# A change to a kernel

A Trainium2 kernel in raw Bass for eight cores. Each change is traced through the code before it is run; then its result is given, and at the end why.

## The inputs

From the reference program:

~~~python
kernel_name = 'mk_seq_postln_d1_jaxref_1024_2c7802'
~~~

The reference program's inputs, by name, type and shape, before any split over the cores:

~~~text
L0_attn_src: float32 [32, 2048, 1024]
L0_attn_ln1_g: float32 [1024]
L0_attn_ln1_b: float32 [1024]
L0_attn_ln2_g: float32 [1024]
L0_attn_ln2_b: float32 [1024]
L0_attn_W1: float32 [1024, 4096]
L0_attn_b1: float32 [4096]
L0_attn_W2: float32 [4096, 1024]
L0_attn_b2: float32 [1024]
L0_ffn_routing_token: float32 [1024]
L0_ffn_gamma_light: float32 [1024]
L0_ffn_w1_light: float32 [1024, 512]
L0_ffn_b1_light: float32 [512]
L0_ffn_w2_light: float32 [512, 1024]
L0_ffn_b2_light: float32 [1024]
L0_ffn_gamma_heavy: float32 [1024]
L0_ffn_w1_heavy: float32 [1024, 4096]
L0_ffn_b1_heavy: float32 [4096]
L0_ffn_w2_heavy: float32 [4096, 1024]
L0_ffn_b2_heavy: float32 [1024]
~~~

## The kernel

This version passes the check below. Parts that the changes do not touch are left out, as marked.

~~~python
import numpy as np
from contextlib import ExitStack
import concourse.bass as bass
import concourse.mybir as mybir
import ml_dtypes
F32 = mybir.dt.float32
F32R = mybir.dt.float32r
BF16 = mybir.dt.bfloat16
I32 = mybir.dt.int32
AF = mybir.ActivationFunctionType
ALU = mybir.AluOpType
AX = mybir.AxisListType
R, S, D, H = 4, 2048, 1024, 16
DFF, LH = 4096, 512
NB_A = R * S // 512
# ... lines 16 to 24 left out
VW = 65
# ... lines 26 to 30 left out
        self.sem = es.enter_context(nc.semaphore(name))
# ... lines 32 to 35 left out
    def mark(self, *key, by=1):
        self.n += by
        self.counts[key] = self.n
        return self.sem
    def also(self, *key):
        self.counts[key] = self.n
    def at(self, *key):
        return self.counts[key] if self.known else 1
# ... lines 44 to 64 left out
def unit_at(k):
    return divmod(k - 4, 5) if 4 <= k < 44 else None
# ... lines 67 to 72 left out
OUT_ORDER = ((4, 5, 6, 7, 0, 1, 2, 3), (0, 1, 2, 3, 4, 5, 6, 7))
# ... lines 74 to 90 left out
def emit(counts):
    nc = bass.Bass("TRN2", target_bir_lowering=False, dynamic_dma_scratch_size=8192)
    es = ExitStack()
    def sig(name):
        return Sig(nc, es, name, counts)
    def din(name, shape):
        return nc.dram_tensor(name, shape, F32, kind="ExternalInput").ap()
    x_in = din("x", [R, S, D]).rearrange("r s d -> (r s) d")
    xt_d = din("xt", [128, 8, R * S])
    out_d = nc.dram_tensor("out", [R, S, D], F32, kind="ExternalOutput").ap().rearrange("r s d -> (r s) d")
    W1d, W2d = din("W1", [32 * 128, D]), din("W2", [32 * 128, D])
    w1ld, w2ld = din("w1l", [4 * 128, D]), din("w2l", [4 * 128, D])
    w1hd, w2hd = din("w1h", [32 * 128, D]), din("w2h", [32 * 128, D])
    ln1_g, ln1_b, ln2_g, ln2_b, b2d, rtd = (
        din(n, [D]) for n in ("ln1_g", "ln1_b", "ln2_g", "ln2_b", "b2", "rt"))
    b2ld, b2hd = din("b2l", [1, D]), din("b2h", [1, D])
    b1c_d, b1lc_d, b1hc_d = din("b1c", [128, 32]), din("b1lc", [128, 4]), din("b1hc", [128, 32])
    g1c_d, o1c_d, glc_d, ghc_d = (din(n, [128, 8]) for n in ("g1c", "o1c", "glc", "ghc"))
    def scratch(name, shape, dtype):
        return nc.dram_tensor(name, shape, dtype, kind="Internal").ap()
    W1b, W2b = scratch("W1b", [32 * 128, D], BF16), scratch("W2b", [32 * 128, D], BF16)
    w1lb, w2lb = scratch("w1lb", [4 * 128, D], BF16), scratch("w2lb", [4 * 128, D], BF16)
    w1hb, w2hb = scratch("w1hb", [32 * 128, D], BF16), scratch("w2hb", [32 * 128, D], BF16)
# ... lines 114 to 117 left out
    later = np.where(kk >= qq, np.float32(BIG), np.float32(0.0))
    earlier = np.where(kk <= qq, np.float32(BIG), np.float32(0.0))
    bf = ml_dtypes.bfloat16
    mk_d = nc.inline_tensor(np.concatenate([later, later, earlier, earlier], 1).astype(bf), "mk_c").ap()
    idf_d = nc.inline_tensor(np.eye(128, dtype=np.float32), "idf_c").ap()
    idb_d = nc.inline_tensor(np.eye(128, dtype=np.float32).astype(bf), "idb_c").ap()
    ones_d = nc.inline_tensor(np.ones((128, 128), np.float32), "ones_c").ap()
    sel = np.zeros((2, 256), np.float32)
    sel[0, 0:128] = 1.0
    sel[1, 128:256] = 1.0
    sel_d = nc.inline_tensor(sel.astype(bf), "sel_c").ap()
    tri_d = nc.inline_tensor((qq < kk).astype(bf), "tri_c").ap()
    nsh_d = nc.inline_tensor(np.tile(np.array([[-SHIFT, EPS_LN]], np.float32), (128, 1)), "nsh_c").ap()
    tok = np.zeros((128, 32), np.float32)
    tok[:, 0::2] = np.arange(16)[None, :]
    tok[:, 1::2] = np.arange(128)[:, None]
    tok_d = nc.inline_tensor(tok.astype(bf), "tok_c").ap()
    iota_d = nc.inline_tensor(np.arange(1024, dtype=np.float32), "iota_c").ap()
    off = [SBASE]
    def sba(name, shape, dtype, at=None):
        per = int(np.prod(shape[1:])) * mybir.dt.size(dtype)
        if at is None:
            at = off[0]
            off[0] = at + ((per + 31) // 32) * 32
        return nc.alloc_sbuf_tensor_at(name, shape, dtype, offset=at).ap()
    X = sba("X", [128, 12 * D], F32)
    XTA = sba("XTA", [128, 8 * 1024], F32R)
    V = sba("V", [128, 8 * H * VW], BF16)
# ... lines 146 to 148 left out
    JK = sba("JK", [128, 1024], BF16, at=l_at)
# ... lines 150 to 154 left out
    XS = sba("XS", [128, 4 * D], F32, at=h_at)
    YT = sba("YT", [128, 8 * 512], BF16, at=h_at + 8 * 1024)
    W = sba("W", [128, NW * 1024], BF16)
    G1, O1, G2, O2, RT = (sba(n, [128, D], F32) for n in ("G1", "O1", "G2", "O2", "RT"))
    NBF = sba("NBF", [128, 4 * D], BF16)
    TMP = sba("TMP", [128, 256], F32)
    B2X = sba("B2X", [128, D], F32, at=h_at)
    RB = sba("RB", [128, 1024], F32)
    IDF, IDB = sba("IDF", [128, 128], F32), sba("IDB", [128, 128], BF16)
    ONES = sba("ONES", [128, 128], F32)
    SEL = sba("SEL", [2, 256], BF16)
    B2T = sba("B2T", [2, D], BF16)
    MK = sba("MK", [128, 512], BF16)
    TRI = sba("TRI", [128, 128], BF16)
    TOK = sba("TOK", [128, 32], BF16)
    NSH = sba("NSH", [128, 2], F32)
    B1C, B1HC, B1LC = sba("B1C", [128, 32], F32), sba("B1HC", [128, 32], F32), sba("B1LC", [128, 4], F32)
    G1C, O1C, GLC, GHC = (sba(n, [128, 8], F32) for n in ("G1C", "O1C", "GLC", "GHC"))
    SC = sba("SC", [128, R * 16], F32)
# ... lines 174 to 183 left out
    BNS, AGG, RS, NBI = {}, {}, {}, {}
    for kind in ("ln1", "ln2", "ln3", "ln4"):
        BNS[kind] = sba("BNS" + kind, [128, 4 * 12], F32)
        AGG[kind] = sba("AGG" + kind, [128, 8], F32)
        RS[kind] = sba("RS" + kind, [128, 4], F32)
        NBI[kind] = sba("NBI" + kind, [128, 4], F32)
    N2, SC2, BI2 = sba("N2", [128, 4], F32), sba("SC2", [128, 4], F32), sba("BI2", [128, 4], F32)
    assert off[0] <= 229344, f"sbuf layout overflow: {off[0]}"
    PS = es.enter_context(nc.psum_tensor("ps", [128, 8, 512], F32))
    d_first, d_const, d_b2x, d_ln2, d_rows = (sig(n) for n in ("d_first", "d_const", "d_b2x", "d_ln2", "d_rows"))
# ... lines 194 to 201 left out
    d_zg = [sig(f"d_zg{i}") for i in range(8)]
    d_score, d_rb, d_iota = sig("d_score"), sig("d_rb"), sig("d_iota")
    landings = (d_first, d_const, d_b2x, d_ln2, d_rows, *d_f, *d_wst, d_wlc, d_whc, *d_w, *d_x, *d_xt, *d_xs, *d_xa, *d_yn, *d_z,
                *d_out, *d_yg, *d_zg, *d_os, d_score, d_rb, d_iota)
    totals = counts.setdefault("totals", {})
    p_s, p_pv, p_h, p_y, p_lh, p_ly, p_t, p_r, p_l = (
        sig(n) for n in ("p_s", "p_pv", "p_h", "p_y", "p_lh", "p_ly", "p_t", "p_r", "p_l"))
    v_add, v_sub, v_x1, v_y2, v_oh, v_l, v_wc = (
        sig(n) for n in ("v_add", "v_sub", "v_x1", "v_y2", "v_oh", "v_l", "v_wc"))
    v_set, v_mask, v_rcp, v_tmp, v_relu, v_y, v_z, v_bn, v_ag, v_ln, v_t, v_dot, v_rt, v_rank = (
        sig(n) for n in ("v_set", "v_mask", "v_rcp", "v_tmp", "v_relu", "v_y", "v_z", "v_bn", "v_ag", "v_ln",
                         "v_t", "v_dot", "v_rt", "v_rank"))
    s_exp, s_act, s_lg, s_nb, s_ap, s_rs, s_rt, s_v = (
        sig(n) for n in ("s_exp", "s_act", "s_lg", "s_nb", "s_ap", "s_rs", "s_rt", "s_v"))
    freed = counts.setdefault("freed", {})
    users = [None] * 8
    sems = {s.name: s.sem for s in (v_tmp, v_relu, v_y, v_z, v_t, v_rt, v_l, s_exp, s_act, s_lg, s_rt)}
# ... lines 219 to 226 left out
    stages = (RB, ST1, RT, G2, O2)
    stage_of = [n % NSTG if n < 55 else (2, 0, 1)[(n - 55) % 3] for n in range(64)]
    stage_old = [max([m for m in range(n) if stage_of[m] == stage_of[n]], default=None) for n in range(64)]
    wseq = []
# ... lines 231 to 237 stand in the diff
        wseq += [("y", s, dh, 2 * fb + j) for dh in range(2) for fb in OUT_ORDER[dh] for j in range(2)]
    wpos = {key: n for n, key in enumerate(wseq)}
# ... lines 240 to 242 left out
    def w_wait(te, key):
        n = wpos[key]
        if n < 64:
            te.wait_ge(v_wc.sem, v_wc.at(n))
# ... lines 247 to 268 left out
    def xtile(b, i, c0=0, c1=D):
        return X[:, xslot(b, i) * D + c0:xslot(b, i) * D + c1]
    def x0_tiles(b):
        return [g for g in range(4 * b + 2 if b else 0, 4 * b + 6) if g < R * 16]
    def light(s):
        return s - 1 if 1 <= s <= NB_A else None
# ... lines 275 to 281 stand in the diff
    def rank_ticks(s):
        if s == 20:
# ... lines 284 to 293 left out
    def sync_program(se):
        for dst, src in ((NSH, nsh_d), (MK, mk_d)):
            se.dma_start(out=dst[:], in_=src).then_inc(d_first.mark("all", by=16), 16)
        for g in range(6):
            sync_first_x(se, g)
        for dst, src in ((IDB, idb_d), (ONES, ones_d), (SEL, sel_d), (TRI, tri_d), (TOK, tok_d),
                         (B1C, b1c_d), (B1HC, b1hc_d), (B1LC, b1lc_d), (G1C, g1c_d), (O1C, o1c_d),
                         (GLC, glc_d), (GHC, ghc_d), (IDF, idf_d)):
            se.dma_start(out=dst[:], in_=src).then_inc(d_const.mark("small", by=16), 16)
        for dst, src in ((B2X, b2d), (O1, ln1_b), (G1, ln1_g)):
            se.dma_start(out=dst[:], in_=src.partition_broadcast(128)).then_inc(d_b2x.mark("all", by=16), 16)
# ... lines 305 to 310 left out
        for i in landings:
            se.wait_ge(i.sem, totals.get(i.name, 1))
    def sync_first_x(se, g):
        se.dma_start(out=X[:, g * D:(g + 1) * D], in_=x_in[g * 128:(g + 1) * 128, :]).then_inc(
            d_x[g].mark(g // 4, by=16), 16)
    def sync_fetch(se, n):
        if stage_old[n] is not None:
            se.wait_ge(v_wc.sem, v_wc.at(stage_old[n]))
        i = stage_of[n]
        se.dma_start(out=stages[i][:], in_=w_home(wseq[n])[0]).then_inc(d_f[i].mark(n, by=16), 16)
# ... lines 321 to 334 left out
    def sync_weight(se, key):
# ... lines 336 to 340 left out
        if key[0] == "h":
            s, k = key[1:]
            f = hidden_at(k)
            src = (W1b if s < NB_A else w1hb)[f * 128:(f + 1) * 128, :]
            if s == NB_A and k == 0:
                se.wait_ge(d_whc.sem, d_whc.at(15))
        elif key[0] == "lh":
            if key[1] == 0 and key[2] == 0:
                se.wait_ge(d_wlc.sem, d_wlc.at("all"))
            src = w1lb[key[2] * 128:(key[2] + 1) * 128, :]
        elif key[0] == "lo":
            n2 = key[2] * 2 + key[3]
            src = w2lb[n2 * 128:(n2 + 1) * 128, :]
        else:
            s, dh, f2 = key[1:]
            n2 = dh * 16 + f2
            src = (W2b if s < NB_A else w2hb)[n2 * 128:(n2 + 1) * 128, :]
# ... lines 358 to 371 left out
    def sync_step(se, s):
        lb = light(s)
        if s == 0:
            sync_first_step(se)
        for k in range(64):
# ... lines 377 to 393 left out
                    se.wait_ge(s_nb.sem, s_nb.at("ln3", lb, i))
                    se.dma_start(out=yn_d[g // 16][(g % 16) * 128:(g % 16 + 1) * 128, :],
                                 in_=NBF[:, i * D:(i + 1) * D]).then_inc(d_yn[i].mark(lb, by=16), 16)
            if k == 42 and lb is not None:
                for i in range(4):
                    g = 4 * lb + i
                    se.wait_ge(v_z.sem, v_z.at(lb, 1, i))
                    se.dma_start(out=z_d[g // 16][(g % 16) * 128:(g % 16 + 1) * 128, :], in_=xtile(lb, i)).then_inc(
                        d_z[i].mark(lb, by=16), 16)
            if k == 54 and lb is not None:
                for i in range(4):
                    g = 4 * lb + i
                    se.wait_ge(s_ap.sem, s_ap.at("ln4", lb, i))
                    se.dma_start(out=out_d[g * 128:(g + 1) * 128, :], in_=xtile(lb, i)).then_inc(
                        d_out[i].mark(lb, by=16), 16)
            if k == 60 and 3 <= s + 2 < NB_A:
                for i in range(4):
                    g = 4 * (s + 2) + i
                    se.wait_ge(d_out[i].sem, d_out[i].at(s - 1))
                    se.dma_start(out=xtile(s + 2, i), in_=x_in[g * 128:(g + 1) * 128, :]).then_inc(
                        d_x[g % 12].mark(s + 2, by=16), 16)
            if s == 0:
# ... lines 416 to 422 stand in the diff
                    for dh in range(2):
                        for f2 in range(2):
# ... lines 425 to 428 left out
        if s + 2 < NB_A:
            se.wait_ge(p_y.sem, p_y.at(s, 1, "w", 7))
            for g in x0_tiles(s + 2):
                i = g - 4 * (s + 2) - 2
                se.dma_start(out=XS[:, i * D:(i + 1) * D], in_=x_in[g * 128:(g + 1) * 128, :]).then_inc(
                    d_xs[i].mark(s + 2, by=16), 16)
    def gpsimd_cast(ge, dst, src, n, sg, key):
        ge.dma_start(out=dst[n * 512:(n + 1) * 512, :], in_=src[n * 512:(n + 1) * 512, :]).then_inc(
            sg.mark(key, by=16), 16)
    def gpsimd_program(ge):
        for p in range(8):
            gpsimd_turned(ge, 0, p)
        for p in range(8):
            gpsimd_turned(ge, 1, p)
        ge.dma_start(out=B2T[0:1, :], in_=b2ld).then_inc(d_rows.mark("rows", by=16), 16)
        ge.dma_start(out=B2T[1:2, :], in_=b2hd).then_inc(d_rows.mark("rows", by=16), 16)
        gpsimd_cast(ge, w1lb, w1ld, 0, d_wlc, "a")
        gpsimd_cast(ge, w2lb, w2ld, 0, d_wlc, "all")
        for s in range(NSTEP):
            gpsimd_step(ge, s)
        gpsimd_scatter(ge, NSTEP - 1)
    def gpsimd_turned(ge, b, p):
        if b >= 1:
            ge.wait_ge(p_s.sem, p_s.at(b - 1, p, 4))
# ... lines 453 to 459 left out
    def gpsimd_scatter(ge, s):
        for i in range(4):
            r, k = (s - NB_A) // 2, 4 * ((s - NB_A) % 2) + i
            if s + 1 < NSTEP:
                ge.wait_ge(p_h.sem, p_h.at(s + 1, 8 + 3 * i))
            ge.wait_ge(v_l.sem, v_l.at(r, "idxg"))
            ge.wait_ge(d_out[i].sem, d_out[i].at(NB_A - 1))
            ge.wait_ge(s_ap.sem, s_ap.at("ln4", s, i))
            ge.indirect_dma_start(
                out=out_d, out_offset=bass.IndirectOffsetOnAxis(ap=IDXG[:, r * 8 + k:r * 8 + k + 1], axis=0),
                in_=xtile(s, i), in_offset=None).then_inc(d_os[i].mark(s, by=16), 16)
    def gpsimd_step(ge, s):
        lb = light(s)
        if lb is not None:
            for i in range(4):
                g = 4 * lb + i
                ge.wait_ge(v_y2.sem, v_y2.at(lb, i))
                ge.dma_start(out=xtile(lb, i), in_=x_in[g * 128:(g + 1) * 128, :], accum_op=ALU.add).then_inc(
                    d_xa[i].mark(lb, by=16), 16)
        if 1 <= s <= 8:
            for n in (2 * s - 2, 2 * s - 1):
                gpsimd_cast(ge, w1hb if n < 8 else w2hb, w1hd if n < 8 else w2hd, n % 8, d_whc, n)
        if s + 2 < NB_A:
            for p in range(8):
                gpsimd_turned(ge, s + 2, p)
# ... lines 485 to 488 left out
    def gpsimd_gather(ge, b, lb):
        r, k0 = (b - NB_A) // 2, 4 * ((b - NB_A) % 2)
        ge.wait_ge(v_l.sem, v_l.at(r, "idx"))
        old = b - 3
        for i in range(4):
            if (b - NB_A) % 2 == 0:
                ge.wait_ge(d_yn[i].sem, d_yn[i].at(4 * r + 3))
                ge.wait_ge(d_z[i].sem, d_z[i].at(4 * r + 3))
            if lb is not None:
                ge.wait_ge(p_t.sem, p_t.at("y", lb, 3))
                ge.wait_ge(d_yn[i].sem, d_yn[i].at(lb))
# ... lines 500 to 522 left out
    banks = counts.setdefault("banks", {})
    def tensor_fill(te, kind, b, f):
        bk = t_bank()
        key = (kind, b, f)
        banks[key] = bk
# ... lines 528 to 530 left out
                    te.wait_ge(s_nb.sem, s_nb.at("ln3", b, i))
# ... lines 532 to 544 left out
    def tensor_unit(te, b, p, u):
        b0 = s_bank(b, p, u)
        unit = attention_units(b)[u]
        if u == 0:
            te.wait_ge(d_xt[p].sem, d_xt[p].at(b))
        take(te, ("s", b, p, u), b0, b0 + 1)
        for kt, q0, nq, c in unit:
            ks = (4 * b + kt) % 8
            qs = (4 * b + q0) % 8
            for h in range(2):
                i = te.matmul(PS[:, b0 + h, c:c + nq * 128],
                              XTA[h * 64:h * 64 + 64, p * 1024 + ks * 128:p * 1024 + ks * 128 + 128],
                              XTA[h * 64:h * 64 + 64, p * 1024 + qs * 128:p * 1024 + (qs + nq) * 128],
                              start=True, stop=True, tile_position=(h * 64, 0))
        i.then_inc(p_s.mark(b, p, u), 1)
    def key_tiles(b, q):
        return [kt for kt in range(q - 2, q + 3) if p_column(b, kt, q) is not None]
    def tensor_pv(te, b, p, q):
# ... lines 563 to 572 left out
        for h in range(2):
            kts = key_tiles(b, q)
            for kt in kts:
# ... lines 576 to 578 left out
                o0 = ((q % 2) * 2 + h) * VW
                i = te.matmul(PS[:, 6, o0:o0 + VW], P[:, at:at + 128], V[:, v0:v0 + VW],
                              start=(kt == kts[0]), stop=(kt == kts[-1]))
        if q % 2:
            i.then_inc(p_pv.mark(b, p, half), 1)
    def tensor_att(te, b, k):
        if sums_at(k):
            tensor_pv(te, b, *sums_at(k))
        if unit_at(k):
            tensor_unit(te, b, *unit_at(k))
    def tensor_hidden(te, s, k):
        bk = f_bank()
        banks["h", s, k] = bk
        w_wait(te, ("h", s, k))
        if k == 0:
            te.wait_ge(v_t.sem, v_t.at("x1", s, 3))
        take(te, ("h", s, k), bk)
        wt = w_tile(("h", s, k))
# ... lines 597 to 600 left out
    def tensor_out(te, s, dh, n, tt):
        key = ("y", s, dh, tt)
        fb = OUT_ORDER[dh][n]
# ... lines 604 to 606 left out
        bk = banks[key]
        if tt == 0:
            w_wait(te, ("y", s, dh, 2 * fb))
            w_wait(te, ("y", s, dh, 2 * fb + 1))
            if dh == 0:
                te.wait_ge(s_act.sem, s_act.at(s, tick_of(4 * fb + 3)))
                if s < NB_A:
                    te.wait_ge(v_relu.sem, v_relu.at(s, tick_of(4 * fb + 2)))
        if n == 0 and s >= NB_A:
            te.matmul(PS[:, bk, :], SEL[0:2, 128:256], B2T[0:2, dh * 512:dh * 512 + 512], start=True, stop=False)
        for fs in range(4 * fb, 4 * fb + 4):
            wt = w_tile(("y", s, dh, fs // 2))
            i = te.matmul(PS[:, bk, :], HT[:, fs * 512 + tt * 128:fs * 512 + tt * 128 + 128],
                          wt[:, (fs % 2) * 512:(fs % 2) * 512 + 512],
                          start=(n == 0 and fs == 4 * fb and s < NB_A), stop=(n == 7 and fs == 4 * fb + 3))
            if tt == 3 and fs % 2:
                i.then_inc(p_y.mark(s, dh, "w", fs // 2), 1)
                if n == 7 and fs == 4 * fb + 3:
                    p_y.also(s, dh, 3)
        if n == 7 and tt < 3:
            i.then_inc(p_y.mark(s, dh, tt), 1)
    def tensor_light_hidden(te, b):
        te.wait_ge(v_t.sem, v_t.at("y", b, 3))
        for f in range(4):
            bk = f_bank()
# ... lines 632 to 634 left out
            wt = w_tile(("lh", b, f))
            for ds in range(8):
                i = te.matmul(PS[:, bk, :], wt[:, ds * 128:ds * 128 + 128], YT[:, ds * 512:ds * 512 + 512],
                              start=(ds == 0), stop=(ds == 7))
            i.then_inc(p_lh.mark(b, f), 1)
    def tensor_light_out(te, b):
        te.wait_ge(s_lg.sem, s_lg.at(b, 3))
        te.wait_ge(d_rows.sem, d_rows.at("rows"))
        for dh in range(2):
            w_wait(te, ("lo", b, dh, 0))
            w_wait(te, ("lo", b, dh, 1))
            for tt in range(4):
                bk = f_bank()
                banks["ly", b, dh, tt] = bk
                take(te, ("ly", b, dh, tt), bk)
                te.matmul(PS[:, bk, :], SEL[0:2, 0:128], B2T[0:2, dh * 512:dh * 512 + 512], start=True, stop=False)
                for fs in range(4):
                    wt = w_tile(("lo", b, dh, fs // 2))
                    i = te.matmul(PS[:, bk, :], HTL[:, fs * 512 + tt * 128:fs * 512 + tt * 128 + 128],
                                  wt[:, (fs % 2) * 512:(fs % 2) * 512 + 512], start=False, stop=(fs == 3))
                    if tt == 3 and fs % 2:
                        i.then_inc(p_ly.mark(b, dh, "w", fs // 2), 1)
                        if fs == 3:
                            p_ly.also(b, dh, 3)
                if tt < 3:
                    i.then_inc(p_ly.mark(b, dh, tt), 1)
    def tensor_route(te, s, k):
        for r, part, i in ROUTE.get((s, k), ()):
            if part == "b":
                te.wait_ge(v_dot.sem, v_dot.at(4 * r + 3, 3))
                bk = t_bank()
                banks["in", r] = bk
                take(te, ("in", r), bk)
                te.transpose(PS[0:16, bk, 0:128], SC[:, r * 16:r * 16 + 16], IDF[:]).then_inc(p_r.mark(r, "in"), 1)
            elif part == "x":
                te.wait_ge(v_rt.sem, v_rt.at(r, N_ITERS - 1, "a"))
                bk = t_bank()
                banks["off", r] = bk
                take(te, ("off", r), bk)
                te.matmul(PS[:, bk, 0:1], ONES[0:1, :], AC[0:1, :], start=True, stop=True).then_inc(
                    p_r.mark(r, "off"), 1)
            elif part == "c":
                te.wait_ge(v_rt.sem, v_rt.at(r, "ftz"))
                bk = t_bank()
                banks["flat", r] = bk
                take(te, ("flat", r), bk)
                te.transpose(PS[0:16, bk, 0:128], R16[:], IDF[:]).then_inc(p_r.mark(r, "flat"), 1)
    def tensor_list(te, s, k):
        if k - 1 in list_ticks(s):
            r, t = list_ticks(s)[k - 1]
            te.wait_ge(v_oh.sem, v_oh.at(r, t))
            bk = t_bank()
# ... lines 687 to 691 left out
    def tensor_program(te):
# ... lines 693 to 697 left out
        for s in range(NSTEP):
            ticks = fill_ticks(s)
            for k in range(64):
# ... lines 701 to 707 left out
                if k in ticks:
                    tensor_fill(te, *ticks[k])
# ... lines 710 to 716 stand in the diff
    def vector_fill(ve, kind, b, f):
        ve.wait_ge(p_t.sem, p_t.at(kind, b, f))
        bk = banks.get((kind, b, f), 6)
        pb = PS[:, bk, :].bitcast(BF16)
        for d2 in range(2):
            ds = 2 * f + d2
            src = pb[:, d2 * 512:d2 * 512 + 512]
# ... lines 724 to 735 left out
        at = ((p * 5 + u) % 8) * 1024
# ... lines 737 to 766 left out
    def vector_affine(ve, kind, b, i, part):
        x = xtile(b, i)
        gain, offset = (G1, O1) if kind == "ln1" else (G2, O2)
        if part == 0:
            ve.scalar_tensor_tensor(x, x, AGG[kind][:, 2 * i:2 * i + 1], gain[:], ALU.subtract,
                                    ALU.mult).then_inc(v_sub.mark(kind, b, i), 1)
        else:
            ve.wait_ge(v_sub.sem, v_sub.at(kind, b, i))
            ve.scalar_tensor_tensor(x, x, RS[kind][:, i:i + 1], offset[:], ALU.mult, ALU.add).then_inc(
                (v_x1 if kind == "ln1" else v_y2).mark(b, i), 1)
    def vector_bn(ve, kind, b, i, half):
        ve.bn_stats(out=BNS[kind][:, i * 12 + half * 6:i * 12 + half * 6 + 6],
                    in_=xtile(b, i, half * 512, half * 512 + 512)).then_inc(v_bn.mark(kind, b, i, half), 1)
    def vector_aggr(ve, kind, b, i):
        ve.wait_ge(v_bn.sem, v_bn.at(kind, b, i, 1))
        ve.bn_aggr(out=AGG[kind][:, 2 * i:2 * i + 2],
                   in_=BNS[kind][:, i * 12:i * 12 + 12].rearrange("p (c s) -> p c s", s=6)).then_inc(
            v_ag.mark(kind, b, i), 1)
    def vector_scale(ve, kind, b, prev):
        mean = AGG[kind][:, 0:8:2]
        rs, nb = RS[kind], NBI[kind]
        if prev is not None and kind == "ln1":
            ve.wait_ge(s_nb.sem, s_nb.at(kind, prev, 3))
        elif prev is not None:
            ve.wait_ge(s_ap.sem, s_ap.at(kind, prev, 3))
        ve.wait_ge(s_rs.sem, s_rs.at(kind, b))
        ve.scalar_tensor_tensor(nb[:], mean, -1.0, rs[:], ALU.mult, ALU.mult).then_inc(v_ln.mark(kind, b), 1)
        if kind == "ln3":
            ve.tensor_tensor(N2[:], rs[:], rs[:], ALU.mult).then_inc(v_ln.mark(kind, b, "r2"), 1)
            ve.wait_ge(v_ln.sem, v_ln.at(kind, b, "r2"))
            ve.tensor_scalar(N2[:], N2[:], -float(D) * EPS_LN, float(D), ALU.mult, ALU.add).then_inc(
                v_ln.mark(kind, b, "n2"), 1)
            ve.wait_ge(v_ln.sem, v_ln.at(kind, b, "n2"))
            ve.tensor_scalar(N2[:], N2[:], 1e-24, None, ALU.max).then_inc(v_ln.mark(kind, b, "n"), 1)
    def vector_scale3(ve, b):
        ve.wait_ge(s_rs.sem, s_rs.at("norm", b))
        ve.scalar_tensor_tensor(SC2[:], N2[:], SQRT_D, RS["ln3"][:], ALU.mult, ALU.mult).then_inc(
            v_ln.mark("ln3", b, "sc2"), 1)
        ve.scalar_tensor_tensor(BI2[:], N2[:], SQRT_D, NBI["ln3"][:], ALU.mult, ALU.mult).then_inc(
            v_ln.mark("ln3", b, "bi2"), 1)
    def vector_y(ve, s, dh, tt):
        ve.wait_ge(p_y.sem, p_y.at(s, dh, tt))
        if dh == 0:
            if s < NB_A:
                ve.wait_ge(v_x1.sem, v_x1.at(s, tt))
            else:
                ve.wait_ge(d_zg[s % 2 * 4 + tt].sem, d_zg[s % 2 * 4 + tt].at(s))
        x = xtile(s, tt, dh * 512, dh * 512 + 512)
        ve.tensor_tensor(x, PS[:, banks.get(("y", s, dh, tt), 0), :], x, ALU.add).then_inc(v_y.mark(s, dh, tt), 1)
        release(v_y, "y", s, dh, tt)
    def vector_route(ve, s, k):
        for r, part, i in ROUTE.get((s, k), ()):
            sc = SC[:, r * 16:r * 16 + 16]
            if part == "b":
# ... lines 821 to 823 left out
                ve.tensor_copy(FL2[:], PS[0:16, banks.get(("in", r), 6), 0:128]).then_inc(v_rt.mark(r, "fl"), 1)
                release(v_rt, "in", r)
            elif part == "u":
# ... lines 827 to 829 left out
                else:
                    ve.wait_ge(v_rt.sem, v_rt.at(r, i - 1, "a"))
                    ve.tensor_scalar(UF[:], FL2[:], AC[0:16, 0:1], 0.0, ALU.add, ALU.min).then_inc(
# ... lines 833 to 927 left out
        ve.wait_ge(v_set.sem, v_set.at("part"))
# ... lines 929 to 957 left out
    def vector_step(ve, s):
        lb = light(s)
# ... lines 960 to 966 left out
        for k in range(64):
            if k < 32 and s < NB_A and k % 2 == 0:
                f = hidden_at(k)
                ve.wait_ge(p_h.sem, p_h.at(s, k))
                ve.tensor_scalar(HT[:, f * 512:(f + 1) * 512], PS[:, banks.get(("h", s, k), 0), :], B1C[:, f:f + 1],
                                 0.0, ALU.add, ALU.max).then_inc(v_relu.mark(s, k), 1)
# ... lines 973 to 980 left out
            if lb is not None:
                if k < 4:
                    if k == 0:
# ... lines 984 to 1001 stand in the diff
                            ve.wait_ge(p_ly.sem, p_ly.at(lb, dh, tt))
                            x = xtile(lb, tt, dh * 512, dh * 512 + 512)
                            ve.tensor_tensor(x, PS[:, banks.get(("ly", lb, dh, tt), 0), :], x, ALU.add).then_inc(
                                v_z.mark(lb, dh, tt), 1)
                            release(v_z, "ly", lb, dh, tt)
                if 33 <= k < 37:
                    i = k - 33
                    ve.wait_ge(v_z.sem, v_z.at(lb, 1, i))
                    vector_bn(ve, "ln4", lb, i, 0)
                    vector_bn(ve, "ln4", lb, i, 1)
# ... lines 1012 to 1020 stand in the diff
                if 48 <= k < 52:
                    vector_ln1(ve, s + 1, k - 48)
                if k == 53:
                    vector_scale(ve, "ln1", s + 1, s)
            if k in ranks:
                vector_rank(ve, *ranks[k])
            if (s in (9, 13, 17) and k == 53) or (s == 20 and k == 45):
                vector_rank_end(ve, ranks[k - 2][0])
            vector_list(ve, s, k)
            if k >= 32:
                for dh, n, tt in out_groups(k):
                    if n == 7:
                        vector_y(ve, s, dh, tt)
                        if dh == 1:
                            ve.wait_ge(v_y.sem, v_y.at(s, 1, tt))
                            vector_bn(ve, last, s, tt, 1)
                            vector_aggr(ve, last, s, tt)
                if 56 <= k < 60:
                    if k == 56:
                        ve.wait_ge(v_y.sem, v_y.at(s, 0, 3))
                    vector_bn(ve, last, s, k - 56, 0)
    def vector_dot(ve, b, i):
        ve.wait_ge(s_ap.sem, s_ap.at("ln3", b, i))
        r, t = b // 4, 4 * (b % 4) + i
        if junk:
            ve.wait_ge(junk[0].sem, junk[1])
        ve.scalar_tensor_tensor(JK[:], xtile(b, i), 1.0, RT[:], ALU.mult, ALU.mult,
                                accum_out=SC[:, r * 16 + t:r * 16 + t + 1]).then_inc(v_dot.mark(b, i), 1)
        junk[:] = v_dot, v_dot.n
    def scalar_unit(sa, b, p, u):
        sa.wait_ge(p_s.sem, p_s.at(b, p, u))
        n = p * 5 + u
        if n >= 8:
            sa.wait_ge(p_pv.sem, p_pv.at(b, (n - 8) // 5, 1))
        b0 = s_bank(b, p, u)
# ... lines 1056 to 1060 left out
    def scalar_v(sa, b, g):
        if b < 2:
            sa.wait_ge(d_x[g % 12].sem, d_x[g % 12].at(g // 4))
            src = X[:, (g % 12) * D:(g % 12) * D + D]
        else:
            i = g - 4 * b - 2
            sa.wait_ge(d_xs[i].sem, d_xs[i].at(b))
            src = XS[:, i * D:i * D + D]
        if b >= 1:
            sa.wait_ge(p_pv.sem, p_pv.at(b - 1, 7, 1))
        dst = V[:, (g % 8) * H * VW:(g % 8 + 1) * H * VW].rearrange("p (h e) -> p h e", e=VW)
        sa.activation(dst[:, :, 0:64], src.rearrange("p (h d) -> p h d", d=64), AF.Identity).then_inc(
            s_v.mark(g), 1)
    def scalar_apply(sa, kind, b, i):
        x = xtile(b, i)
        sa.activation(x, x, AF.Identity, bias=NBI[kind][:, i:i + 1], scale=RS[kind][:, i:i + 1]).then_inc(
            s_ap.mark(kind, b, i), 1)
    def scalar_rstd(sa, kind, b, prev):
        rs = RS[kind]
        sa.wait_ge(v_ag.sem, v_ag.at(kind, b, 3))
        if prev is not None and kind == "ln1":
            sa.wait_ge(v_x1.sem, v_x1.at(prev, 3))
        elif prev is not None and kind == "ln2":
            sa.wait_ge(v_y2.sem, v_y2.at(prev, 3))
        elif prev is not None:
            sa.wait_ge(v_ln.sem, v_ln.at(kind, prev, *(("bi2",) if kind == "ln3" else ())))
        sa.activation(rs[:], AGG[kind][:, 1:8:2], AF.Ln, bias=NSH[:, 1:2], scale=1.0).then_inc(
            s_rs.mark(kind, b, "log"), 1)
        sa.wait_ge(s_rs.sem, s_rs.at(kind, b, "log"))
        sa.activation(rs[:], rs[:], AF.Exp, bias=0.0, scale=-0.5).then_inc(s_rs.mark(kind, b), 1)
    def scalar_norm(sa, b):
        sa.wait_ge(v_ln.sem, v_ln.at("ln3", b, "n"))
        sa.activation(N2[:], N2[:], AF.Ln).then_inc(s_rs.mark("norm", b, "log"), 1)
        sa.wait_ge(s_rs.sem, s_rs.at("norm", b, "log"))
        sa.activation(N2[:], N2[:], AF.Exp, bias=0.0, scale=-0.5).then_inc(s_rs.mark("norm", b), 1)
    def scalar_ln1(sa, b, i):
        if i == 0:
            sa.wait_ge(v_ln.sem, v_ln.at("ln1", b))
# ... lines 1099 to 1104 left out
        sa.activation(NBF[:, i * D:(i + 1) * D], xtile(b, i), AF.Identity, bias=NBI["ln1"][:, i:i + 1],
                      scale=RS["ln1"][:, i:i + 1]).then_inc(s_nb.mark("ln1", b, i), 1)
    def scalar_ln3(sa, b, i):
        if i == 0:
            sa.wait_ge(v_ln.sem, v_ln.at("ln3", b, "bi2"))
# ... lines 1110 to 1116 stand in the diff
        if b < NB_A:
            sa.wait_ge(d_z[i].sem, d_z[i].at(b))
        scalar_apply(sa, "ln4", b, i)
    def scalar_route(sa, s, k):
        for r, part, i in ROUTE.get((s, k), ()):
# ... lines 1122 to 1147 left out
    def scalar_step(sa, s):
        lb = light(s)
        if lb is not None and s < NB_A:
            scalar_rstd(sa, "ln2", lb, lb - 1 if lb else None)
        for k in range(64):
# ... lines 1153 to 1167 left out
            if s > NB_A and k == 2:
                scalar_rstd(sa, "ln4", s - 1, s - 2)
# ... lines 1170 to 1182 stand in the diff
                                      bias=B1LC[:, n:n + 1], scale=1.0).then_inc(s_lg.mark(lb, n), 1)
                        release(s_lg, "lh", lb, n)
# ... lines 1185 to 1199 left out
    totals.update((s.name, s.n) for s in landings)
# ... lines 1201 to 1218 left out
def kernel(**inputs):
    from concourse.bass_utils import run_bass_kernel_spmd
    def a(name):
        return np.ascontiguousarray(np.asarray(inputs[name], dtype=np.float32))
    x = a("L0_attn_src")
    w = {"W1": _hidden_tiles(a("L0_attn_W1")), "W2": _out_tiles(a("L0_attn_W2")),
         "w1l": _hidden_tiles(a("L0_ffn_w1_light")), "w2l": _out_tiles(a("L0_ffn_w2_light")),
         "w1h": _hidden_tiles(a("L0_ffn_w1_heavy")), "w2h": _out_tiles(a("L0_ffn_w2_heavy")),
         "ln1_g": a("L0_attn_ln1_g"), "ln1_b": a("L0_attn_ln1_b"), "ln2_g": a("L0_attn_ln2_g"),
         "ln2_b": a("L0_attn_ln2_b"), "b2": a("L0_attn_b2"), "rt": a("L0_ffn_routing_token"),
         "b2l": a("L0_ffn_b2_light").reshape(1, 1024), "b2h": a("L0_ffn_b2_heavy").reshape(1, 1024),
         "b1c": _columns(a("L0_attn_b1")), "b1lc": _columns(a("L0_ffn_b1_light")),
         "b1hc": _columns(a("L0_ffn_b1_heavy")), "g1c": _columns(a("L0_attn_ln1_g")),
         "o1c": _columns(a("L0_attn_ln1_b")), "glc": _columns(a("L0_ffn_gamma_light")),
         "ghc": _columns(a("L0_ffn_gamma_heavy"))}
    nc = build()
# ... lines 1235 to 1241 left out
    return out.astype(np.float32, copy=False)
~~~

## The check

Each version is built for the chip and then run in the instruction-level simulator with its race detector on. The run must end, and the outputs must be finite and agree with the reference within bounds. A version can fail by a data race, a semaphore race, a deadlock, NaN or inf, wrong values, a read of memory that it has not written, or a refusal by the build. The simulator fills memory that was never written with NaN and refuses most reads of bytes that still belong to an earlier tile. The race detector takes semaphore waits and drains, with what follows from them, as order. Queue order serves between TensorE's matmuls and transposes, except in the row-tile case below; on another engine it does not order a compute instruction's write after an earlier compute instruction's read, whatever the distance. It also counts as data races, when nothing orders them, two engines on one PSUM bank and 32-partition quadrant, reads included; two matmuls from different row tiles of one tiling mode into one bank and quadrant; and two Pool instructions in which different Q7 cores both read or both write the same 16 partitions, the cores being counted from each operand's start partition. A wait on an engine's compute instruction covers its earlier compute instructions. Most reads of SBUF or PSUM bytes last written under another tensor's name are refused, padding included.

## Change 1, to the kernel above

~~~diff
--- before.py
+++ after.py
@@ -103,7 +103,7 @@
     w1hd, w2hd = din("w1h", [32 * 128, D]), din("w2h", [32 * 128, D])
     ln1_g, ln1_b, ln2_g, ln2_b, b2d, rtd = (
         din(n, [D]) for n in ("ln1_g", "ln1_b", "ln2_g", "ln2_b", "b2", "rt"))
-    b2ld, b2hd = din("b2l", [1, D]), din("b2h", [1, D])
+    b2ld, b2hd = din("b2l", [D]), din("b2h", [D])
     b1c_d, b1lc_d, b1hc_d = din("b1c", [128, 32]), din("b1lc", [128, 4]), din("b1hc", [128, 32])
     g1c_d, o1c_d, glc_d, ghc_d = (din(n, [128, 8]) for n in ("g1c", "o1c", "glc", "ghc"))
     def scratch(name, shape, dtype):
@@ -122,10 +122,6 @@
     idf_d = nc.inline_tensor(np.eye(128, dtype=np.float32), "idf_c").ap()
     idb_d = nc.inline_tensor(np.eye(128, dtype=np.float32).astype(bf), "idb_c").ap()
     ones_d = nc.inline_tensor(np.ones((128, 128), np.float32), "ones_c").ap()
-    sel = np.zeros((2, 256), np.float32)
-    sel[0, 0:128] = 1.0
-    sel[1, 128:256] = 1.0
-    sel_d = nc.inline_tensor(sel.astype(bf), "sel_c").ap()
     tri_d = nc.inline_tensor((qq < kk).astype(bf), "tri_c").ap()
     nsh_d = nc.inline_tensor(np.tile(np.array([[-SHIFT, EPS_LN]], np.float32), (128, 1)), "nsh_c").ap()
     tok = np.zeros((128, 32), np.float32)
@@ -162,8 +158,7 @@
     RB = sba("RB", [128, 1024], F32)
     IDF, IDB = sba("IDF", [128, 128], F32), sba("IDB", [128, 128], BF16)
     ONES = sba("ONES", [128, 128], F32)
-    SEL = sba("SEL", [2, 256], BF16)
-    B2T = sba("B2T", [2, D], BF16)
+    B2 = sba("B2", [128, D], BF16)
     MK = sba("MK", [128, 512], BF16)
     TRI = sba("TRI", [128, 128], BF16)
     TOK = sba("TOK", [128, 32], BF16)
@@ -206,8 +201,8 @@
     totals = counts.setdefault("totals", {})
     p_s, p_pv, p_h, p_y, p_lh, p_ly, p_t, p_r, p_l = (
         sig(n) for n in ("p_s", "p_pv", "p_h", "p_y", "p_lh", "p_ly", "p_t", "p_r", "p_l"))
-    v_add, v_sub, v_x1, v_y2, v_oh, v_l, v_wc = (
-        sig(n) for n in ("v_add", "v_sub", "v_x1", "v_y2", "v_oh", "v_l", "v_wc"))
+    v_add, v_sub, v_x1, v_y2, v_oh, v_l, v_wc, v_ap, v_b2 = (
+        sig(n) for n in ("v_add", "v_sub", "v_x1", "v_y2", "v_oh", "v_l", "v_wc", "v_ap", "v_b2"))
     v_set, v_mask, v_rcp, v_tmp, v_relu, v_y, v_z, v_bn, v_ag, v_ln, v_t, v_dot, v_rt, v_rank = (
         sig(n) for n in ("v_set", "v_mask", "v_rcp", "v_tmp", "v_relu", "v_y", "v_z", "v_bn", "v_ag", "v_ln",
                          "v_t", "v_dot", "v_rt", "v_rank"))
@@ -231,7 +226,7 @@
     for s in range(NSTEP):
         for k in range(32):
             wseq.append(("h", s, k))
-            if k == 22 and 1 <= s <= NB_A:
+            if k == 23 and 1 <= s <= NB_A:
                 wseq += [("lh", s - 1, f) for f in range(4)]
         if 1 <= s <= NB_A:
             wseq += [("lo", s - 1, dh, f2) for dh in range(2) for f2 in range(2)]
@@ -275,7 +270,7 @@
     def fill_ticks(s):
         out = {}
         if light(s) is not None:
-            out.update({17 + f: ("y", s - 1, f) for f in range(4)})
+            out.update({19 + f: ("y", s - 1, f) for f in range(4)})
         if s + 1 < NSTEP:
             out.update({57 + f: ("x1", s + 1, f) for f in range(4)})
         return out
@@ -296,7 +291,7 @@
             se.dma_start(out=dst[:], in_=src).then_inc(d_first.mark("all", by=16), 16)
         for g in range(6):
             sync_first_x(se, g)
-        for dst, src in ((IDB, idb_d), (ONES, ones_d), (SEL, sel_d), (TRI, tri_d), (TOK, tok_d),
+        for dst, src in ((IDB, idb_d), (ONES, ones_d), (TRI, tri_d), (TOK, tok_d),
                          (B1C, b1c_d), (B1HC, b1hc_d), (B1LC, b1lc_d), (G1C, g1c_d), (O1C, o1c_d),
                          (GLC, glc_d), (GHC, ghc_d), (IDF, idf_d)):
             se.dma_start(out=dst[:], in_=src).then_inc(d_const.mark("small", by=16), 16)
@@ -416,7 +411,7 @@
                 continue
             if k < 32:
                 sync_weight(se, ("h", s, k))
-                if k == 22 and lb is not None:
+                if k == 23 and lb is not None:
                     for f in range(4):
                         sync_weight(se, ("lh", lb, f))
                 if k == 31 and lb is not None:
@@ -440,8 +435,7 @@
             gpsimd_turned(ge, 0, p)
         for p in range(8):
             gpsimd_turned(ge, 1, p)
-        ge.dma_start(out=B2T[0:1, :], in_=b2ld).then_inc(d_rows.mark("rows", by=16), 16)
-        ge.dma_start(out=B2T[1:2, :], in_=b2hd).then_inc(d_rows.mark("rows", by=16), 16)
+        ge.dma_start(out=B2[:], in_=b2ld.partition_broadcast(128)).then_inc(d_rows.mark("light", by=16), 16)
         gpsimd_cast(ge, w1lb, w1ld, 0, d_wlc, "a")
         gpsimd_cast(ge, w2lb, w2ld, 0, d_wlc, "all")
         for s in range(NSTEP):
@@ -476,6 +470,9 @@
                 ge.wait_ge(v_y2.sem, v_y2.at(lb, i))
                 ge.dma_start(out=xtile(lb, i), in_=x_in[g * 128:(g + 1) * 128, :], accum_op=ALU.add).then_inc(
                     d_xa[i].mark(lb, by=16), 16)
+        if s == NB_A:
+            ge.wait_ge(v_ap.sem, v_ap.at(lb, 3))
+            ge.dma_start(out=B2[:], in_=b2hd.partition_broadcast(128)).then_inc(d_rows.mark("heavy", by=16), 16)
         if 1 <= s <= 8:
             for n in (2 * s - 2, 2 * s - 1):
                 gpsimd_cast(ge, w1hb if n < 8 else w2hb, w1hd if n < 8 else w2hd, n % 8, d_whc, n)
@@ -582,10 +579,10 @@
         if q % 2:
             i.then_inc(p_pv.mark(b, p, half), 1)
     def tensor_att(te, b, k):
+        if unit_at(k):
+            tensor_unit(te, b, *unit_at(k))
         if sums_at(k):
             tensor_pv(te, b, *sums_at(k))
-        if unit_at(k):
-            tensor_unit(te, b, *unit_at(k))
     def tensor_hidden(te, s, k):
         bk = f_bank()
         banks["h", s, k] = bk
@@ -612,13 +609,11 @@
                 te.wait_ge(s_act.sem, s_act.at(s, tick_of(4 * fb + 3)))
                 if s < NB_A:
                     te.wait_ge(v_relu.sem, v_relu.at(s, tick_of(4 * fb + 2)))
-        if n == 0 and s >= NB_A:
-            te.matmul(PS[:, bk, :], SEL[0:2, 128:256], B2T[0:2, dh * 512:dh * 512 + 512], start=True, stop=False)
         for fs in range(4 * fb, 4 * fb + 4):
             wt = w_tile(("y", s, dh, fs // 2))
             i = te.matmul(PS[:, bk, :], HT[:, fs * 512 + tt * 128:fs * 512 + tt * 128 + 128],
                           wt[:, (fs % 2) * 512:(fs % 2) * 512 + 512],
-                          start=(n == 0 and fs == 4 * fb and s < NB_A), stop=(n == 7 and fs == 4 * fb + 3))
+                          start=(n == 0 and fs == 4 * fb), stop=(n == 7 and fs == 4 * fb + 3))
             if tt == 3 and fs % 2:
                 i.then_inc(p_y.mark(s, dh, "w", fs // 2), 1)
                 if n == 7 and fs == 4 * fb + 3:
@@ -639,7 +634,6 @@
             i.then_inc(p_lh.mark(b, f), 1)
     def tensor_light_out(te, b):
         te.wait_ge(s_lg.sem, s_lg.at(b, 3))
-        te.wait_ge(d_rows.sem, d_rows.at("rows"))
         for dh in range(2):
             w_wait(te, ("lo", b, dh, 0))
             w_wait(te, ("lo", b, dh, 1))
@@ -647,11 +641,10 @@
                 bk = f_bank()
                 banks["ly", b, dh, tt] = bk
                 take(te, ("ly", b, dh, tt), bk)
-                te.matmul(PS[:, bk, :], SEL[0:2, 0:128], B2T[0:2, dh * 512:dh * 512 + 512], start=True, stop=False)
                 for fs in range(4):
                     wt = w_tile(("lo", b, dh, fs // 2))
                     i = te.matmul(PS[:, bk, :], HTL[:, fs * 512 + tt * 128:fs * 512 + tt * 128 + 128],
-                                  wt[:, (fs % 2) * 512:(fs % 2) * 512 + 512], start=False, stop=(fs == 3))
+                                  wt[:, (fs % 2) * 512:(fs % 2) * 512 + 512], start=(fs == 0), stop=(fs == 3))
                     if tt == 3 and fs % 2:
                         i.then_inc(p_ly.mark(b, dh, "w", fs // 2), 1)
                         if fs == 3:
@@ -661,7 +654,7 @@
     def tensor_route(te, s, k):
         for r, part, i in ROUTE.get((s, k), ()):
             if part == "b":
-                te.wait_ge(v_dot.sem, v_dot.at(4 * r + 3, 3))
+                te.wait_ge(v_dot.sem, v_dot.at(4 * r + 3, "scaled"))
                 bk = t_bank()
                 banks["in", r] = bk
                 take(te, ("in", r), bk)
@@ -710,7 +703,7 @@
                 tensor_route(te, s, k)
                 tensor_list(te, s, k)
                 if light(s) is not None:
-                    if k == 22:
+                    if k == 23:
                         tensor_light_hidden(te, s - 1)
                     if k == 31:
                         tensor_light_out(te, s - 1)
@@ -787,8 +780,10 @@
         rs, nb = RS[kind], NBI[kind]
         if prev is not None and kind == "ln1":
             ve.wait_ge(s_nb.sem, s_nb.at(kind, prev, 3))
+        elif prev is not None and kind == "ln4":
+            ve.wait_ge(s_ap.sem, s_ap.at(kind, prev, 3))
         elif prev is not None:
-            ve.wait_ge(s_ap.sem, s_ap.at(kind, prev, 3))
+            ve.wait_ge(s_nb.sem, s_nb.at(kind, prev, 3))
         ve.wait_ge(s_rs.sem, s_rs.at(kind, b))
         ve.scalar_tensor_tensor(nb[:], mean, -1.0, rs[:], ALU.mult, ALU.mult).then_inc(v_ln.mark(kind, b), 1)
         if kind == "ln3":
@@ -810,7 +805,7 @@
             if s < NB_A:
                 ve.wait_ge(v_x1.sem, v_x1.at(s, tt))
             else:
-                ve.wait_ge(d_zg[s % 2 * 4 + tt].sem, d_zg[s % 2 * 4 + tt].at(s))
+                ve.wait_ge(v_b2.sem, v_b2.at(s, tt))
         x = xtile(s, tt, dh * 512, dh * 512 + 512)
         ve.tensor_tensor(x, PS[:, banks.get(("y", s, dh, tt), 0), :], x, ALU.add).then_inc(v_y.mark(s, dh, tt), 1)
         release(v_y, "y", s, dh, tt)
@@ -984,24 +979,30 @@
                         ve.wait_ge(s_rs.sem, s_rs.at("ln2", lb))
                     vector_affine(ve, "ln2", lb, k, 0)
                     vector_affine(ve, "ln2", lb, k, 1)
-                if 4 <= k < 8:
-                    i = k - 4
+                if 7 <= k < 11:
+                    i = k - 7
                     ve.wait_ge(d_xa[i].sem, d_xa[i].at(lb))
                     vector_bn(ve, "ln3", lb, i, 0)
                     vector_bn(ve, "ln3", lb, i, 1)
                     vector_aggr(ve, "ln3", lb, i)
-                if k == 9:
+                if k == 13:
                     vector_scale(ve, "ln3", lb, lb - 1 if lb else None)
-                if k == 10:
+                if k == 14:
                     vector_scale3(ve, lb)
-                if 12 <= k < 16:
-                    vector_dot(ve, lb, k - 12)
+                if 11 <= k < 15:
+                    vector_dot(ve, lb, k - 11)
+                if k == 16:
+                    vector_dot_scale(ve, lb)
+                if 20 <= k < 24:
+                    vector_light_base(ve, lb, k - 20)
                 if k == 31:
                     for dh in range(2):
                         for tt in range(4):
                             ve.wait_ge(p_ly.sem, p_ly.at(lb, dh, tt))
                             x = xtile(lb, tt, dh * 512, dh * 512 + 512)
-                            ve.tensor_tensor(x, PS[:, banks.get(("ly", lb, dh, tt), 0), :], x, ALU.add).then_inc(
+                            ve.wait_ge(v_ap.sem, v_ap.at(lb, tt))
+                            ve.scalar_tensor_tensor(x, PS[:, banks.get(("ly", lb, dh, tt), 0), :],
+                                                    NBI["ln3"][:, tt:tt + 1], x, ALU.add, ALU.add).then_inc(
                                 v_z.mark(lb, dh, tt), 1)
                             release(v_z, "ly", lb, dh, tt)
                 if 33 <= k < 37:
@@ -1012,9 +1013,9 @@
                     vector_aggr(ve, "ln4", lb, i)
                 if k == 38:
                     vector_scale(ve, "ln4", lb, lb - 1 if lb else None)
-            if s < NB_A and 20 <= k < 28:
-                i, part = divmod(k - 20, 2)
-                if k == 20:
+            if s < NB_A and 24 <= k < 32:
+                i, part = divmod(k - 24, 2)
+                if k == 24:
                     ve.wait_ge(s_nb.sem, s_nb.at("ln1", s, 3))
                 vector_affine(ve, "ln1", s, i, part)
             if s + 1 < NB_A:
@@ -1022,6 +1023,8 @@
                     vector_ln1(ve, s + 1, k - 48)
                 if k == 53:
                     vector_scale(ve, "ln1", s + 1, s)
+            if s >= NB_A and k - (22 if s == 20 else 33) in range(4):
+                vector_heavy_base(ve, s, k - (22 if s == 20 else 33))
             if k in ranks:
                 vector_rank(ve, *ranks[k])
             if (s in (9, 13, 17) and k == 53) or (s == 20 and k == 45):
@@ -1040,13 +1043,30 @@
                         ve.wait_ge(v_y.sem, v_y.at(s, 0, 3))
                     vector_bn(ve, last, s, k - 56, 0)
     def vector_dot(ve, b, i):
-        ve.wait_ge(s_ap.sem, s_ap.at("ln3", b, i))
+        ve.wait_ge(v_ag.sem, v_ag.at("ln3", b, i))
         r, t = b // 4, 4 * (b % 4) + i
         if junk:
             ve.wait_ge(junk[0].sem, junk[1])
-        ve.scalar_tensor_tensor(JK[:], xtile(b, i), 1.0, RT[:], ALU.mult, ALU.mult,
+        ve.scalar_tensor_tensor(JK[:], xtile(b, i), AGG["ln3"][:, 2 * i:2 * i + 1], RT[:], ALU.subtract, ALU.mult,
                                 accum_out=SC[:, r * 16 + t:r * 16 + t + 1]).then_inc(v_dot.mark(b, i), 1)
         junk[:] = v_dot, v_dot.n
+    def vector_dot_scale(ve, b):
+        sc = SC[:, b * 4:b * 4 + 4]
+        ve.wait_ge(v_dot.sem, v_dot.at(b, 3))
+        ve.wait_ge(s_rs.sem, s_rs.at("ln3", b))
+        ve.tensor_tensor(sc, sc, RS["ln3"][:], ALU.mult).then_inc(v_dot.mark(b, "scaled"), 1)
+    def vector_light_base(ve, b, i):
+        if b == 0 and i == 0:
+            ve.wait_ge(d_rows.sem, d_rows.at("light"))
+        ve.wait_ge(s_nb.sem, s_nb.at("ln3", b, i))
+        x = xtile(b, i)
+        ve.scalar_tensor_tensor(x, x, RS["ln3"][:, i:i + 1], B2[:], ALU.mult, ALU.add).then_inc(v_ap.mark(b, i), 1)
+    def vector_heavy_base(ve, b, i):
+        if b == NB_A and i == 0:
+            ve.wait_ge(d_rows.sem, d_rows.at("heavy"))
+        ve.wait_ge(d_zg[b % 2 * 4 + i].sem, d_zg[b % 2 * 4 + i].at(b))
+        x = xtile(b, i)
+        ve.tensor_tensor(x, x, B2[:], ALU.add).then_inc(v_b2.mark(b, i), 1)
     def scalar_unit(sa, b, p, u):
         sa.wait_ge(p_s.sem, p_s.at(b, p, u))
         n = p * 5 + u
@@ -1083,7 +1103,10 @@
         elif prev is not None and kind == "ln2":
             sa.wait_ge(v_y2.sem, v_y2.at(prev, 3))
         elif prev is not None:
-            sa.wait_ge(v_ln.sem, v_ln.at(kind, prev, *(("bi2",) if kind == "ln3" else ())))
+            if kind == "ln3":
+                sa.wait_ge(v_ap.sem, v_ap.at(prev, 3))
+            else:
+                sa.wait_ge(v_ln.sem, v_ln.at(kind, prev))
         sa.activation(rs[:], AGG[kind][:, 1:8:2], AF.Ln, bias=NSH[:, 1:2], scale=1.0).then_inc(
             s_rs.mark(kind, b, "log"), 1)
         sa.wait_ge(s_rs.sem, s_rs.at(kind, b, "log"))
@@ -1110,7 +1133,6 @@
             sa.wait_ge(p_t.sem, p_t.at("x1", b + 1, 3))
         sa.activation(NBF[:, i * D:(i + 1) * D], xtile(b, i), AF.Identity, bias=BI2[:, i:i + 1],
                       scale=SC2[:, i:i + 1]).then_inc(s_nb.mark("ln3", b, i), 1)
-        scalar_apply(sa, "ln3", b, i)
     def scalar_ln4(sa, b, i):
         if i == 0:
             sa.wait_ge(v_ln.sem, v_ln.at("ln4", b))
@@ -1170,13 +1192,13 @@
             if s > NB_A and 4 <= k < 8:
                 scalar_ln4(sa, s - 1, k - 4)
             if lb is not None:
-                if k == 8:
+                if k == 12:
                     scalar_rstd(sa, "ln3", lb, lb - 1 if lb else None)
-                if k == 9:
+                if k == 13:
                     scalar_norm(sa, lb)
-                if 11 <= k < 15:
-                    scalar_ln3(sa, lb, k - 11)
-                if k == 22:
+                if 15 <= k < 19:
+                    scalar_ln3(sa, lb, k - 15)
+                if k == 23:
                     for n in range(4):
                         sa.wait_ge(p_lh.sem, p_lh.at(lb, n))
                         sa.activation(HTL[:, n * 512:(n + 1) * 512], PS[:, banks.get(("lh", lb, n), 0), :], AF.Gelu,
@@ -1226,7 +1248,7 @@
          "w1h": _hidden_tiles(a("L0_ffn_w1_heavy")), "w2h": _out_tiles(a("L0_ffn_w2_heavy")),
          "ln1_g": a("L0_attn_ln1_g"), "ln1_b": a("L0_attn_ln1_b"), "ln2_g": a("L0_attn_ln2_g"),
          "ln2_b": a("L0_attn_ln2_b"), "b2": a("L0_attn_b2"), "rt": a("L0_ffn_routing_token"),
-         "b2l": a("L0_ffn_b2_light").reshape(1, 1024), "b2h": a("L0_ffn_b2_heavy").reshape(1, 1024),
+         "b2l": a("L0_ffn_b2_light"), "b2h": a("L0_ffn_b2_heavy"),
          "b1c": _columns(a("L0_attn_b1")), "b1lc": _columns(a("L0_ffn_b1_light")),
          "b1hc": _columns(a("L0_ffn_b1_heavy")), "g1c": _columns(a("L0_attn_ln1_g")),
          "o1c": _columns(a("L0_attn_ln1_b")), "glc": _columns(a("L0_ffn_gamma_light")),
~~~

### Trace

1. Hunks in order.
   - `b2ld`, `b2hd` become `[D]`; `sel`, `SEL`, `B2T` go; `B2` [128,1024] bf16 arrives; signals `v_ap`, `v_b2` are new.
   - The `lh` weights move from tick 22 to 23 in `wseq`, sync, tensor and scalar; "y" fills move from 17..20 to 19..22.
   - Pool fills `B2` by broadcast ("light"), and refills it at `s == NB_A` ("heavy").
   - `tensor_att` issues the unit before the sums. The bias matmuls and the `d_rows` wait leave TensorE; `start` moves to the first real matmul.
   - Route part "b" waits for `"scaled"`.
   - Vector ln3 work is retimed, with new `vector_dot_scale`, `vector_light_base`, `vector_heavy_base`. The light add takes `NBI["ln3"]`; the ln1 affine moves to 24..31.
   - `scalar_rstd` for ln3 waits on `v_ap`; `scalar_apply` of ln3 goes; scalar ln3 ticks shift by 4. Host reshapes go.

2. Space: `SEL` took 512 B and `B2T` 2048 B per partition; `B2` takes 2048 B. The layout shrinks by 512 B.

3. `B2` as a buffer. Both loads are broadcasts with an fp32 to bf16 cast, issued from Pool; the Trainium skill allows a casting DMA only there. The sources are `[D]`, the shape that `partition_broadcast` already takes for `b2d`. "light" is 16 and "heavy" 32 on `d_rows`. Can the wait for 16 be met by the second load? The second is issued after `v_ap.at(15, 3)`, which follows the light wait in vector's program, so each wait has one meaning. That `v_ap` also covers all 64 light reads, so the overwrite is ordered. First heavy read (b=16, i=0) waits for 32, and later reads follow it.

4. Does Pool's wait at step 16 close a cycle? `v_ap(15,3)` is vector tick 23 of step 16. It needs `s_nb("ln3",15,3)` from scalar tick 18, and the accumulating DMAs, which Pool issued just above the wait. Hidden work of step 16 needs a gather printed as its own function whose call lines are left out; the `4*b..` waits shown point backwards. The fills "x1" for step 16 run in step 15, so their data precedes this wait. No cycle appears.

5. Arithmetic. Old: x·rs+nb, then PSUM with bias, plus x. New: x·rs+B2, then PSUM + nb + x. Equal. Old score: sum((x·rs+nb)·rt); new: rs·sum((x−mean)·rt), with nb = −mean·rs. Equal. `SC[:, b*4:b*4+4]` matches r·16+4(b%4)+i = 4b+i: b=0 gives 0..3, b=6 gives 24..27, b=15 gives 60..63. Heavy: z+B2, then plus PSUM, as before. Values agree up to rounding.

6. Accumulation flags. Light: `start=(fs == 0)`, stop at 3, first write clears the bank. Heavy: n=0 with fs=4·fb starts, and `OUT_ORDER[0]` begins at fb=4, so fs=16 is the first issued. Sound.

7. In-place write of x in `vector_light_base`. Earlier readers are bn (retired by the `v_bn` wait in aggr), the dots (`v_dot.at(b,3)` waited in `vector_dot_scale` at tick 16) and scalar ln3 (`s_nb` waited). The light add waits `v_ap.at(lb, tt)`. All ordered.

8. `NBI["ln3"]` now lives until tick 31. Is the next write, step s+1 tick 13, ordered after those vector reads, since vector queue order does not serve? At ticks 33..36 vector waits `v_z.at(lb, 1, i)`, up to i=3, covering all eight adds. RAW: the add follows `s_nb`, which scalar issued after `v_ln "bi2"`, later than the NBI write. Closed both ways.

9. `RS["ln3"]`: readers are scale, scale3, dot_scale and light_base, the last at tick 23. The next scalar write waits `v_ap.at(prev, 3)`, which covers the earlier vector readers. `AGG["ln3"]`: the dot reads the mean after `v_ag`; the next aggr, a step later, follows the `v_dot` wait, while scale's mean read and scalar's variance read are behind the `s_nb` waits of ticks 20..23. `N2`, `SC2`, `BI2`: the writes at ticks 13 and 14 follow `s_nb(prev,3)`, which came after bi2, and `scalar_norm` precedes that too. Closed.

10. Retimed chain for lb: aggr at 7..10, rstd at scalar 12, scale at vector 13, norm at scalar 13, scale3 at vector 14, ln3 at scalar 15..18, fills at tensor 19..22. Each waits on a tick no later than its own, and rstd, scale, norm, scale3 and ln3 keep their old relative offsets (8, 9, 9, 10, 11). The yn stores in sync wait for scalar tick 18 where 14 stood; the tick of that line is left out.

11. Light hidden at 23 waits `v_t("y", b, 3)`, whose transpose is tick 22; the gap was two and is one. In tensor tick 23 the printed route and list calls precede the light hidden, so vector can reach its tick 23. The vector tick that calls `vector_fill` is left out; a tick up to 23 is safe. Weight order agrees in `wseq`, sync and tensor.
    Scalar does the Gelu after hidden 23. Could bank release hang if scalar's own hidden activation came after it in the tick? At step 16, with vector's relu off (`s < NB_A`), the same tick pairing at 22 already ran, so order there is the same.

12. `tensor_att` swap. A unit's `take` needs an older exp, and exp n ≥ 8 waits `p_pv(b,(n-8)//5,1)`. For n=8 that is pair 0. A cycle would need those sums in the very tick of a unit that reuses exp 8's bank. `sums_at` and `s_bank` are left out, so this cannot be decided from the printed lines.

13. Route "b" waits for vector tick 16, a tick later than the last dot before; the `ROUTE` table is left out. A hang would need `(s,16)` with vector's route call ahead of the scale; nothing printed shows it.

14. ln1 affine at 24..31: it waits `s_nb("ln1", s, 3)` at 24, part 1 waits `v_sub`, and `v_x1` is first needed in `vector_y` past 32. Heavy base: waits `d_zg`, marks `v_b2`; `vector_y` waits `v_b2` for dh=0, and dh=1 follows. The operands are SBUF fp32 and bf16 with one PSUM input at most, and all start at partition 0.

15. `s_ap("ln3")` is no longer marked; the printed users (scale, dot) were moved off it.

16. Weighing: no certain fault was met. The riskiest new access is the late read of `NBI["ln3"]`, closed by `ve.wait_ge(v_z.sem, v_z.at(lb, 1, i))`. What remains is a possible hang in steps 11 to 13 on left-out ticks. The forecast is a pass.

Verdict before the run: it passes the check (chance of passing: 78 in 100).

### Result

The version passed the check. It also gave the right result on a Trainium2 chip.

## Why change 1 passed

A near version failed with a data race:

~~~text
RaceCondition: Single-core race (core 0)
WRITE(HTL_47) without proper synchronization with prior op WRITE(JK_48) which is DVE instruction #414, but this WRITE is only synchronized with DVE instructions through #409.
Prior Instruction I-29460 : DVE TensorScalarPtr out=[dt.bfloat16@JK_48_set:[[1024, 128], [1, 1024]], dt.float32@SC_81_set+2:[[64, 128], [1, 1]]] in=[dt.float32@X_43_set+2048:[[12288, 128], [1, 1024]], 1, dt.float32@RT_60_set:[[1024, 128], [1, 1024]]] op0=AluOpType.mult reverse0=False op1=AluOpType.mult reverse1=False apply_transpose=False is_tensor_scalar_addr=False is_scalar_tensor_tensor=True is_tensor_tensor_scan=False negate_second_output=False  update:S[v_dot]++1
[cut]
~~~

From that version to this one (the hunks that bear on the fault; 18 others are left out):

~~~diff
--- before.py
+++ after.py
@@ -995,6 +990,10 @@
                 if k == 14:
                     vector_scale3(ve, lb)
+                if 11 <= k < 15:
+                    vector_dot(ve, lb, k - 11)
+                if k == 16:
+                    vector_dot_scale(ve, lb)
                 if 20 <= k < 24:
-                    vector_dot(ve, lb, k - 20)
+                    vector_light_base(ve, lb, k - 20)
                 if k == 31:
                     for dh in range(2):
@@ -1041,11 +1044,28 @@
                     vector_bn(ve, last, s, k - 56, 0)
     def vector_dot(ve, b, i):
-        ve.wait_ge(s_ap.sem, s_ap.at("ln3", b, i))
+        ve.wait_ge(v_ag.sem, v_ag.at("ln3", b, i))
         r, t = b // 4, 4 * (b % 4) + i
         if junk:
             ve.wait_ge(junk[0].sem, junk[1])
-        ve.scalar_tensor_tensor(JK[:], xtile(b, i), 1.0, RT[:], ALU.mult, ALU.mult,
+        ve.scalar_tensor_tensor(JK[:], xtile(b, i), AGG["ln3"][:, 2 * i:2 * i + 1], RT[:], ALU.subtract, ALU.mult,
                                 accum_out=SC[:, r * 16 + t:r * 16 + t + 1]).then_inc(v_dot.mark(b, i), 1)
         junk[:] = v_dot, v_dot.n
+    def vector_dot_scale(ve, b):
+        sc = SC[:, b * 4:b * 4 + 4]
+        ve.wait_ge(v_dot.sem, v_dot.at(b, 3))
+        ve.wait_ge(s_rs.sem, s_rs.at("ln3", b))
+        ve.tensor_tensor(sc, sc, RS["ln3"][:], ALU.mult).then_inc(v_dot.mark(b, "scaled"), 1)
+    def vector_light_base(ve, b, i):
+        if b == 0 and i == 0:
+            ve.wait_ge(d_rows.sem, d_rows.at("light"))
+        ve.wait_ge(s_nb.sem, s_nb.at("ln3", b, i))
+        x = xtile(b, i)
+        ve.scalar_tensor_tensor(x, x, RS["ln3"][:, i:i + 1], B2[:], ALU.mult, ALU.add).then_inc(v_ap.mark(b, i), 1)
+    def vector_heavy_base(ve, b, i):
+        if b == NB_A and i == 0:
+            ve.wait_ge(d_rows.sem, d_rows.at("heavy"))
+        ve.wait_ge(d_zg[b % 2 * 4 + i].sem, d_zg[b % 2 * 4 + i].at(b))
+        x = xtile(b, i)
+        ve.tensor_tensor(x, x, B2[:], ALU.add).then_inc(v_b2.mark(b, i), 1)
     def scalar_unit(sa, b, p, u):
         sa.wait_ge(p_s.sem, p_s.at(b, p, u))
@@ -1176,6 +1199,4 @@
                 if 15 <= k < 19:
                     scalar_ln3(sa, lb, k - 15)
-                if 19 <= k < 23:
-                    scalar_apply(sa, "ln3", lb, k - 19)
                 if k == 23:
                     for n in range(4):
~~~

The place most easily broken is `JK`, the junk output of `vector_dot`, placed with `at=l_at`. HTL's own placement is left out, but the near version's message sets a write of `HTL_47` against one of `JK_48`, so the two overlap.

That message names the pair's DVE side: instruction #414, reading X at 2048 and accumulating into `SC` column 2, so the dot of b=0, i=2. The near version ran `vector_dot(ve, lb, k - 20)` at ticks 20..23, behind `scalar_apply` at 19..22. The writer of `HTL` was ordered only through DVE #409; it is likely the Gelu at scalar tick 23, ordered through `p_lh`, then the "y" fills and `v_t`. The dot came after the instruction that this chain waited on.

This version waits on `v_ag` and runs `vector_dot(ve, lb, k - 11)` at ticks 11..14. The fills need `s_nb("ln3")`, which needs `bi2` from vector tick 14. A fill ahead of dot 3 would have to stand ahead of `vector_scale3`, and the two would block each other. So every dot precedes the fills, and `te.wait_ge(v_t.sem, v_t.at("y", b, 3))` covers it by the check's rule that a wait on an engine's compute instruction covers its earlier compute instructions. The kernel before the change had the dots at 12..15 and fills from 17.

`NBI["ln3"]`, held until tick 31, is closed by the `v_z` waits.

The trace in hindsight. Step 4 misquotes the gather: its printed waits use `4 * r + 3` and `lb`, not `4*b..`; its conclusion that no cycle appears is borne out by the run. Steps 7 to 9 carried the forecast: they closed the in-place x, `NBI["ln3"]`, `RS["ln3"]` and `AGG["ln3"]` with printed waits, and the counts hold on recount (64 light reads, `d_rows` 16 then 32, columns 24..27 for b=6). The overlap of `JK` with `HTL`, where the near version raced, was not examined in any step, although the dots' move to 11..14 stands in the change's diff and `at=l_at` is printed in the kernel. The pass also settles the hangs left open in steps 11, 12 and 13, which rested on the left-out vector fill tick, `sums_at`, `s_bank` and `ROUTE`.

To carry over. When a change moves an instruction that writes a throwaway output placed at a shared offset, check that it still comes before the instruction whose wait orders the overlapping buffer's next writer.
